# A change to a kernel

A Trainium2 kernel in raw Bass. Each change is traced through the code before it is run; then its result is given, and at the end why.

## The inputs

From the reference program:

~~~python
kernel_name = 'mk_vit_tower_cls_d1_tok_img512_r4_ab0b83'
~~~

The reference program's inputs, by name, type and shape:

~~~text
x: float32 [64, 3, 224, 224]
cls_tok: float32 [1, 1, 128]
L0_tok_conv_w: float32 [768, 128]
L0_tok_conv_b: float32 [128]
L0_tok_cls_token: float32 [1, 1, 128]
L0_tok_pos_embed: float32 [1, 197, 128]
L0_tok_ln1_w: float32 [4, 128]
L0_tok_ln1_b: float32 [4, 128]
L0_tok_qkv_w: float32 [4, 128, 384]
L0_tok_qkv_b: float32 [4, 384]
L0_tok_proj_w: float32 [4, 128, 128]
L0_tok_proj_b: float32 [4, 128]
L0_tok_ln2_w: float32 [4, 128]
L0_tok_ln2_b: float32 [4, 128]
L0_tok_fc1_w: float32 [4, 128, 256]
L0_tok_fc1_b: float32 [4, 256]
L0_tok_fc2_w: float32 [4, 256, 128]
L0_tok_fc2_b: float32 [4, 128]
L0_tok_norm_w: float32 [128]
L0_tok_norm_b: float32 [128]
L0_attn_Wq: float32 [128, 128]
L0_attn_Wk: float32 [128, 128]
L0_attn_Wv: float32 [128, 128]
L0_attn_Wo: float32 [128, 128]
L0_attn_pW1: float32 [64, 1]
L0_attn_pb1: float32 [64]
L0_attn_pW2: float32 [1, 64]
L0_attn_pb2: float32 [1]
L0_ffn_Wq: float32 [128, 1024]
L0_ffn_bq: float32 [1024]
L0_ffn_keys: float32 [8, 2, 64, 64]
L0_ffn_w_down: float32 [4096, 128]
L0_ffn_w_up: float32 [4096, 128]
~~~

## The kernel

This version passes the check below. Parts that the changes do not touch are left out, as marked.

~~~python
from contextlib import ExitStack
import concourse.bass as bass
from concourse import mybir
ALU = mybir.AluOpType
ACT = mybir.ActivationFunctionType
AX = mybir.AxisListType
F32 = mybir.dt.float32
DIM = 128
HEADS = 8
HD = DIM // HEADS
HID = 256
PATCHES = 196
TOK = PATCHES + 1
C = 99
W = 2 * C
KC = 3 * 16 * 16 // 128
G = 4
EPS = 1e-5
# ... lines 19 to 25 left out
class Count:
    made = []
    def __init__(self, sem, per):
        self.sem, self.per = sem, per
        Count.made.append(self)
    def after(self, it, k):
        return it * self.per + (k + 1)
# ... lines 33 to 93 left out
def build_tower(nc, ctx, B, DEPTH, x_in, base_in, convw_in, layer_in, h, ident):
    NG = B // G
    sb = lambda name, shape: ctx.enter_context(nc.sbuf_tensor(name, shape, F32))
    sem = lambda name: ctx.enter_context(nc.semaphore(name))
# ... lines 98 to 140 left out
    with ExitStack() as c2:
        sb = lambda name, shape, dt=F32: c2.enter_context(nc.sbuf_tensor(name, shape, dt))
        wts = sb("wts", [128, 2, NW])
        identb = sb("identb", [128, 128], BF16)
        stats = sb("stats", [C, 2, G, 2, 6])
        mv = sb("mv", [C, 2, G, 2, 2])
        rstd = sb("rstd", [C, 2, G, 2])
# ... lines 148 to 165 left out
        bank = lambda name, p=128: c2.enter_context(nc.psum_tensor(name, [p, 512], F32))
# ... lines 167 to 169 left out
        WK = [bank(f"WK{i}") for i in range(3)]
# ... lines 171 to 181 left out
        filled = sem("filled")
        stats_done = [sem(f"stats_done{n}") for n in range(2)]
        mv_done = [sem(f"mv_done{n}") for n in range(2)]
        veps_done = [sem(f"veps_done{n}") for n in range(2)]
# ... lines 186 to 190 left out
        s_ready, s_taken, st_ready, st_taken = (sem(x) for x in ("s_ready", "s_taken", "st_ready", "st_taken"))
# ... lines 192 to 196 left out
        def upto(eng, semaphore, count):
            if count > 0:
                eng.wait_ge(semaphore, count)
# ... lines 200 to 279 left out
            def scores(n, j, p):
                if p == 0 and j % 2 == 0:
                    upto(pe, stacked[j // 2], 16 * 2 * len(QPARTS) * (n + 1))
                upto(pe, s_taken, 4 * number(n, j) + p)
                for hh in range(2):
                    for qc in range(2):
                        mm = nc.tensor.matmul(S[:, hh, qc * W:qc * W + W], qs[0:STACK, n % 2, 2 * p + hh, j, qc * C:qc * C + C],
                                              ks[0:STACK, n % 2, 2 * p + hh, j, :], start=True, stop=True)
                mm.then_inc(s_ready, 1)
# ... lines 289 to 390 left out
            def exps(n, j, p):
                upto(act, st_ready, 4 * number(n, j) + p + 1)
                if p == 0:
                    upto(act, av_half, number(n, j))
                if p == 2:
                    upto(act, av_ready, number(n, j))
                A.activation(probs[:, p].rearrange("p h k w -> p h (k w)"), ST[:, :, 0:2 * W], ACT.Exp,
                             scale=float(HD) ** -0.5).then_inc(st_taken, 1)
# ... lines 399 to 418 left out
            def copy_out(n, j):
                upto(act, av_ready, number(n, j) + 1)
                if number(n, j) >= 2:
                    ready(act, "turn", *divmod(number(n, j) - 2, G))
                A.copy(oraw[:, j % 2].rearrange("p h w -> p (h w)"), AV[:, 0:2 * W]).then_inc(av_taken, 1)
# ... lines 424 to 450 left out
        def _(dve):
            V = nc.vector
            def statistics(n, norm, a):
                for j in (2 * a, 2 * a + 1):
                    for c in range(2):
                        V.bn_stats(stats[:, norm, j, c, :], h[:, img(n) + j, c, :]).then_inc(stats_done[norm], 1)
# ... lines 457 to 462 left out
            def normalise(n, norm, a):
                upto(dve, rstd_done[norm], n + 1)
                for j in (2 * a, 2 * a + 1):
                    for c in range(2):
                        zz = V.tensor_scalar(z[:, norm, j, c, :], h[:, img(n) + j, c, :], mv[:, norm, j, c, 0:1],
                                             rstd[:, norm, j, c:c + 1], ALU.subtract, ALU.mult)
                    zz.then_inc(z_done[norm], 1)
# ... lines 470 to 548 left out
            def deviations(n, norm):
                upto(pool, mv_done[norm], n + 1)
                P.tensor_scalar(rstd[:, norm], mv[:, norm, :, :, 1], EPS, None, ALU.add).then_inc(veps_done[norm], 1)
                upto(pool, veps_done[norm], n + 1)
                P.tensor_tensor(rstd[:, norm], rstd[:, norm], neghalf[:], ALU.pow).then_inc(rstd_done[norm], 1)
# ... lines 554 to 587 left out
def build_norm(nc, B, normw_in, cls_in, h):
    with ExitStack() as ctx:
        sb = lambda name, shape: ctx.enter_context(nc.sbuf_tensor(name, shape, F32))
        sem = lambda name: ctx.enter_context(nc.semaphore(name))
        wb = sb("norm_wb", [C, 2, DIM])
        stats = sb("n_stats", [C, G, 2, 6])
        mv = sb("n_mv", [C, G, 2, 2])
        rstd = sb("n_rstd", [C, G, 2])
        neghalf = sb("n_neghalf", [C, G, 2])
        z = sb("n_z", [C, 2, G, 2, DIM])
        loaded, spare, filled, cls_stored = sem("norm_loaded"), sem("n_spare"), sem("n_filled"), sem("cls_stored")
        stats_done = Count(sem("n_stats_done"), 2 * G)
        mv_done = Count(sem("n_mv_done"), 1)
        veps_done = Count(sem("n_veps_done"), 1)
# ... lines 602 to 614 left out
        def _(dve):
            def statistics(it, img):
                for j in range(G):
                    for c in range(2):
                        nc.vector.bn_stats(stats[:, j, c, :], h[:, img + j, c, :]).then_inc(stats_done.sem, 1)
                dve.wait_ge(stats_done.sem, stats_done.after(it, 2 * G))
                dve.sem_inc(spare, 1)
                for j in range(G):
                    for c in range(2):
                        agg = nc.vector.bn_aggr(mv[:, j, c, :], stats[:, j, c, :])
                agg.then_inc(mv_done.sem, 1)
# ... lines 626 to 658 left out
SEG = 2 * HEADS
ROWS = HEADS * W
AT = -(-ROWS // 128)
AU = -(-AT // 2)
def build_attention(nc, B, attw_in, h, ident, tokens):
# ... lines 664 to 667 left out
    with ExitStack() as ctx:
        sb = lambda name, shape: ctx.enter_context(nc.sbuf_tensor(name, shape, F32))
        sem = lambda name: ctx.enter_context(nc.semaphore(name))
        wts = sb("a_wts", [128, ANW])
        stats = sb("a_stats", [C, 2, 6])
        mv = sb("a_mv", [C, 2, 2])
        rstd = sb("a_rstd", [C, 2])
        nmean = sb("a_nmean", [C, 2])
# ... lines 676 to 678 left out
        zT = sb("a_zT", [128, W])
# ... lines 680 to 685 left out
        top = sb("a_top", [128, AT, 24])
# ... lines 687 to 692 left out
        OT = ctx.enter_context(nc.psum_tensor("a_OT", [128, 512], F32))
# ... lines 694 to 699 left out
        loaded, spare, filled = sem("a_loaded"), sem("a_spare"), sem("a_filled")
        tokens_stored = sem("a_tokens_stored")
        stats_done = Count(sem("a_stats_done"), 2)
        mv_done = Count(sem("a_mv_done"), 1)
        nmean_done = Count(sem("a_nmean_done"), 1)
        veps_done = Count(sem("a_veps_done"), 1)
        rstd_done = Count(sem("a_rstd_done"), 1)
        shift_done = Count(sem("a_shift_done"), 1)
# ... lines 708 to 729 left out
        added = Count(sem("a_added"), 1)
# ... lines 731 to 734 left out
        def upto(eng, count, n, k):
            eng.wait_ge(count.sem, count.after(n, k))
# ... lines 737 to 819 left out
        def _(act):
            def normalise(n, img):
                upto(act, shift_done, n, 1)
                act.sem_inc(spare, 1)
                for c in range(2):
                    zz = nc.scalar.activation(z[:, c, :], h[:, img, c, :], ACT.Identity, scale=rstd[:, c:c + 1],
                                              bias=shift[:, c:c + 1])
                zz.then_inc(z_done.sem, 1)
# ... lines 828 to 837 left out
            def magnitudes(n, par):
                for u in range(AU):
                    upto(act, scores_ready, n, u + 1)
                    for t in tiles_of[u]:
                        r = rows[t]
                        ab = nc.scalar.activation(mag[0:r, par, t, :], SC[u % 2][0:r, t % 2 * W:t % 2 * W + W], ACT.Abs,
                                                  accum_out=total[0:r, par, t:t + 1])
# ... lines 845 to 877 left out
        def _(dve):
            V = nc.vector
# ... lines 880 to 883 left out
            def statistics(n):
                upto(dve, stats_done, n, 2)
                upto(dve, shift_done, n, 0)
                dve.sem_inc(spare, 1)
                for c in range(2):
                    agg = V.bn_aggr(mv[:, c, :], stats[:, c, :])
                agg.then_inc(mv_done.sem, 1)
# ... lines 891 to 935 left out
            V.memset(v[:], 0.0).then_inc(filled, 1)
            V.memset(mag[:, :, AT - 1, :], 0.0).then_inc(filled, 1)
            V.memset(left[:, :, AT - 1, :], 0.0).then_inc(filled, 1)
            V.memset(total[:, :, AT - 1:AT], 0.0).then_inc(filled, 1)
            V.memset(top[:, AT - 1, :], 0.0).then_inc(filled, 1)
            dve.wait_ge(filled, 6)
# ... lines 942 to 945 left out
            with steps(dve) as it:
                for k in range(UNROLL):
# ... lines 948 to 950 left out
                    hp = h[:, bass.ds(n, 1), :, :].rearrange("p i c d -> p (i c d)")
                    V.tensor_tensor(hp, hp, PR[:, 0:2 * DIM], ALU.add).then_inc(added.sem, 1)
                    upto(dve, added, n, 1)
                    dve.sem_inc(spare, 1)
        @block.gpsimd
        def _(pool):
            def deviations(n):
                upto(pool, mv_done, n, 1)
                upto(pool, z_done, n, 0)
                pool.sem_inc(spare, 1)
                nc.gpsimd.tensor_scalar(nmean[:], mv[:, :, 0], -1.0, None, ALU.mult).then_inc(nmean_done.sem, 1)
                nc.gpsimd.tensor_scalar(rstd[:], mv[:, :, 1], EPS, None, ALU.add).then_inc(veps_done.sem, 1)
                upto(pool, veps_done, n, 1)
                nc.gpsimd.tensor_tensor(rstd[:], rstd[:], neghalf[:], ALU.pow).then_inc(rstd_done.sem, 1)
                upto(pool, nmean_done, n, 1)
                upto(pool, rstd_done, n, 1)
                nc.gpsimd.tensor_tensor(shift[:], nmean[:], rstd[:], ALU.mult).then_inc(shift_done.sem, 1)
            def weigh(n, par):
                upto(pool, coef_done, n, 4)
                upto(pool, cleared, n, 6)
                pool.sem_inc(spare, 1)
                nc.gpsimd.tensor_tensor(wgt[:], mag[:, par], left[:, par], ALU.subtract).then_inc(kept.sem, 1)
                upto(pool, kept, n, 1)
                nc.gpsimd.tensor_tensor(wgt[:], wgt[:], small[:, 3:4, :].rearrange("p o s -> p s o").to_broadcast([128, AT, W]),
                                        ALU.mult).then_inc(scaled.sem, 1)
            nc.gpsimd.memset(neghalf[:], -0.5).then_inc(filled, 1)
            pool.wait_ge(filled, 6)
# ... lines 978 to 987 left out
FK = 64
TK = 8
NP = 32
TP = 128
STEP = 2 * TP
TG = 32
TL = 2
TURN = 4
# ... lines 996 to 1002 stand in the diff
    BF16 = mybir.dt.bfloat16
    U32 = mybir.dt.uint32
    R = SEG * TK
    T = B * W
    NS = -(-T // STEP)
# ... lines 1008 to 1010 left out
    with ExitStack() as ctx:
        sb = lambda name, shape, dt=F32: ctx.enter_context(nc.sbuf_tensor(name, shape, dt))
        sem = lambda name: ctx.enter_context(nc.semaphore(name))
        bank = lambda name: ctx.enter_context(nc.psum_tensor(name, [128, 512], F32))
        wd = sb("f_wd", [DIM, NP, 128])
        wu = sb("f_wu", [128, NP, DIM])
        wc = sb("f_wc", [128, 2 * HEADS * FK])
        bias = sb("f_bias", [3, 2 * HEADS * FK], BF16)
        ones = sb("f_ones", [3, TP], BF16)
# ... lines 1020 to 1027 stand in the diff
        neghalf = sb("f_neghalf", [TP, 2])
        z = sb("f_z", [TP, 2, DIM])
        zT = sb("f_zT", [128, 2, STEP])
        sc = sb("f_sc", [TP, 2, 2, HEADS, 2, FK])
        top = sb("f_top", [TP, SEG, 2, TK])
        topi = sb("f_topi", [TP, TK, 2, 2, HEADS], U32)
# ... lines 1034 to 1042 left out
        got = sb("f_got", [TP, 2, R])
        even = sb("f_even", [TP, R], BF16)
        odd = sb("f_odd", [TP, R])
        cols = sb("f_cols", [TP, 2, R], BF16)
        wcol = sb("f_wcol", [TP, R])
        wparts = sb("f_wparts", [TP, 3, R], BF16)
# ... lines 1049 to 1077 stand in the diff
        shift_done = Count(sem("f_shift_done"), 1)
        z_done = Count(sem("f_z_done"), 1)
        z_turned = Count(sem("f_z_turned"), 1)
        z_taken = Count(sem("f_z_taken"), 1)
        s_ready = Count(sem("f_s_ready"), 4)
        s_taken = Count(sem("f_s_taken"), 4)
        cols_done = Count(sem("f_cols_done"), 1)
        idx_ready = Count(sem("f_idx_ready"), 1)
        idx_taken = Count(sem("f_idx_taken"), 2)
        diff_done = Count(sem("f_diff_done"), 1)
        exp_done = Count(sem("f_exp_done"), 1)
        inner_ready = Count(sem("f_inner_ready"), NP // 2)
        inner_taken = Count(sem("f_inner_taken"), NP // 2)
        hot_done = Count(sem("f_hot_done"), GROUPS)
        hotc_done = Count(sem("f_hotc_done"), GROUPS)
        hotp_done = Count(sem("f_hotp_done"), GROUPS)
        aa_ready = [Count(sem(f"f_aa_ready{i}"), UNITS // 2) for i in range(2)]
        aa_taken = [Count(sem(f"f_aa_taken{i}"), UNITS // 2) for i in range(2)]
        half_weighed = Count(sem("f_half_weighed"), 1)
        out_ready = Count(sem("f_out_ready"), 1)
        added = Count(sem("f_added"), 1)
        start(nc)
        def upto(eng, count, it, k):
            eng.wait_ge(count.sem, count.after(it, k))
# ... lines 1102 to 1104 left out
        with ExitStack() as c2:
            qt = c2.enter_context(nc.sbuf_tensor("f_qt", [FK, 2 * HEADS, DIM], F32))
            kt = c2.enter_context(nc.sbuf_tensor("f_kt", [FK, 2 * HEADS, FK], F32))
            bt = c2.enter_context(nc.sbuf_tensor("f_bt", [FK, 2 * HEADS, TP], F32))
# ... lines 1109 to 1116 left out
            def _(sp):
                sp.dma_start(qt[:], ffnq_in).then_inc(loaded, 16)
                sp.dma_start(kt[:], ffnk_in).then_inc(loaded, 16)
                sp.dma_start(bt[:], ffnb_in).then_inc(loaded, 16)
# ... lines 1121 to 1124 left out
                for k in range(3):
                    sp.dma_start(bias[k:k + 1, :], bparts[0:1, k, :]).then_inc(bias_loaded, 16)
                sp.wait_ge(bias_loaded, 48)
            @block.tensor
            def _(pe):
                pe.wait_ge(loaded, 48)
                for n in range(2):
                    for s in range(8):
                        mm = nc.tensor.matmul(IN[n][:, s * FK:s * FK + FK], qt[:, 8 * n + s, :], kt[:, 8 * n + s, :],
                                              start=True, stop=True)
# ... lines 1135 to 1150 stand in the diff
                nc.vector.memset(ones[:], 1.0).then_inc(filled, 1)
                for a in range(TK):
                    nc.vector.memset(places8[:, a, 0:R], float(RANK0 + TK * a))
                    last = nc.vector.memset(places8[:, a, R:2 * R], float(a))
                last.then_inc(filled, 1)
                nc.vector.tensor_copy(identb[:], ident[:]).then_inc(filled, 1)
                dve.wait_ge(comp_taken, 4)
# ... lines 1158 to 1166 left out
                dve.wait_ge(split, 5)
        hot = sb("f_hot", [128, 2, TG // TL, 128, TL], BF16)
        act_in = sb("f_act", [128, 2, NP, STEP])
        hotp = sb("f_hotp", [128, 2, TG // TL, 3, NP, TL], BF16)
        block = ctx.enter_context(nc.Block())
        @block.sync
# ... lines 1173 to 1180 stand in the diff
                    sp.wait_ge(stored[n % 2], 16 * (n // 2))
                sp.dma_start(hr[:, n % 2], rows(tokens, n)).then_inc(hr_loaded[n % 2], 16)
            def store(n):
                upto(sp, added, n, 1)
                if n == NS - 1:
                    sp.wait_ge(stored[(n - 1) % 2], 16 * ((n - 1) // 2 + 1))
                sp.dma_start(rows(out, n), hr[:, n % 2]).then_inc(stored[n % 2], 16)
            load_x(0)
            load_x(1)
            for n in range(NS):
                load_r(n)
                if n + 2 < NS:
                    load_x(n + 2)
                if n:
                    store(n - 1)
            store(NS - 1)
            for p in range(2):
                sp.wait_ge(stored[p], 16 * (NS // 2))
        @block.tensor
        def _(pe):
            def turn_z(fr):
                if not isinstance(fr, int) or fr >= 2:
                    upto(pe, idx_taken, fr - 2, 2)
                elif fr == 1:
                    upto(pe, s_taken, 0, 4)
                upto(pe, z_done, fr, 1)
                for c in range(2):
                    mm = nc.tensor.transpose(WK[:, c * TP:c * TP + TP], z[:, c, :], ident[:])
                mm.then_inc(z_turned.sem, 1)
            def scores(fr, par, k):
                upto(pe, z_taken, fr, 1)
# ... lines 1212 to 1219 stand in the diff
                upto(pe, split_step, fr, 5)
                wk = WK[:].bitcast(BF16)
                for k in range(2):
                    mm = nc.tensor.transpose(wk[:, k * TP:k * TP + TP], cols[:, k, :], identb[:])
                for k in range(3):
                    mm = nc.tensor.transpose(wk[:, (2 + k) * TP:(3 + k) * TP], wparts[:, k, :], identb[:])
                mm.then_inc(idx_ready.sem, 1)
            def inner(fr, par, some):
                for k in some:
                    if k >= 2:
                        upto(pe, inner_taken, fr, k - 1)
                    else:
                        upto(pe, inner_taken, fr, 0)
                        upto(pe, z_taken, fr, 1)
                    for m in range(2):
                        mm = nc.tensor.matmul(IN[k % 2][:, m * STEP:m * STEP + STEP], wd[:, 2 * k + m, :], zT[:, par, :],
                                              start=True, stop=True)
                    mm.then_inc(inner_ready.sem, 1)
            def weights(n, u):
                g, slot = u // 2, u % 2
                upto(pe, hot_done, n, g + 1)
                upto(pe, aa_taken[slot], n, u // 2)
                for t in range(UNIT):
# ... lines 1243 to 1249 stand in the diff
            def project(n, par, c):
                if c == 0:
# ... lines 1252 to 1262 stand in the diff
            for fr in range(2):
                turn_z(fr)
                for k in range(4):
                    scores(fr, fr, k)
            inner(0, 0, range(NP // 2))
            for n, pair, par, has1, has2, behind in steps(pe):
                if behind:
# ... lines 1270 to 1286 stand in the diff
        def _(act):
            def normalise(fr, par):
                upto(act, shift_done, fr, 1)
                act.sem_inc(spare, 1)
                for c in range(2):
# ... lines 1292 to 1297 stand in the diff
            def copy_scores(fr, par, k):
                c, f = k // 2, k % 2
                upto(act, s_ready, fr, k + 1)
                nc.scalar.copy(sc[:, par, c, 4 * f:4 * f + 4].rearrange("p h s k -> p (h s k)"), WK[:]).then_inc(s_taken.sem, 1)
            def relu(fr, par, some):
                for k in some:
                    upto(act, inner_ready, fr, k + 1)
                    nc.scalar.activation(act_in[:, par, 2 * k:2 * k + 2, :].rearrange("p n w -> p (n w)"), IN[k % 2][:],
                                         ACT.Relu).then_inc(inner_taken.sem, 1)
            def copy_cols(fr, par):
                upto(act, idx_ready, fr, 1)
                wk = WK[:].bitcast(BF16)
                nc.scalar.copy(idx[:, par], wk[:, 0:2 * TP].rearrange("p (n t) -> p n t", n=2)).then_inc(idx_taken.sem, 1)
# ... lines 1311 to 1350 stand in the diff
            segs = [(c, hd, side) for c in range(2) for hd in range(HEADS) for side in range(2)]
            n_step = [0]
            def mark(ins):
                n_step[0] = n_step[0] % dve_step.per + 1
                ins.then_inc(dve_step.sem, 1)
            def met(fr):
                upto(dve, dve_step, fr, n_step[0])
                dve.sem_inc(spare, 1)
# ... lines 1359 to 1385 stand in the diff
                dve.sem_inc(spare, 1)
                for s in range(SEG):
                    last = V.max(best[:, s, :], pairs[:, s].rearrange("p a b -> p (a b)"))
                last.then_inc(pairs_found.sem, 1)
            def pair_numbers(fr):
                upto(dve, pairs_found, fr, 1)
                dve.sem_inc(spare, 1)
                for s in range(SEG):
                    last = V.max_index(besti[:, s // HEADS, :, s % HEADS], best[:, s, :], pairs[:, s].rearrange("p a b -> p (a b)"))
# ... lines 1395 to 1409 left out
            def numbers_at_ranks(fr):
                upto(dve, topf_done, fr, 1)
                met(fr)
                mark(V.tensor_tensor(pick[:].rearrange("p a (e k h) -> p (a e) k h", k=TK, h=HEADS),
                                     same[:].rearrange("p a (e k h) -> p (a e) k h", k=TK, h=HEADS),
                                     topf[:].rearrange("p a d c h -> p (a d c) h").rearrange("p e (o h) -> p e o h", o=1
                                                                                            ).to_broadcast([TP, 4 * TK, TK, HEADS]),
                                     ALU.mult))
# ... lines 1418 to 1439 stand in the diff
                V.tensor_scalar(cols[:, 1, :], even[:], -float(EVEN0), 0.5, ALU.add, ALU.mult)
                met(fr)
                V.scalar_tensor_tensor(cols[:, 0, :], odd[:], float(FK), got[:, 0],
                                       ALU.mult, ALU.add).then_inc(cols_done.sem, 1)
            def spread(x, k):
                return x.rearrange("p (a o l) -> p a o l", o=1, l=TL).to_broadcast([128, TG // TL, k, TL])
            def hot_group(n, par, g):
                t0 = g * TG
# ... lines 1448 to 1457 left out
                dve.sem_inc(spare, 1)
                upto(dve, hotc_done, n, g + 1)
                e = 3 * t0 // TL
                V.tensor_tensor(hotp[:, g % 2], hotc[:].rearrange("p o a n l -> p a o n l").to_broadcast([128, TG // TL, 3, NP, TL]),
                                part[:, par].rearrange("p a k l -> p (a k) l")[:, e:e + 3 * TG // TL].rearrange(
                                    "p (e o) l -> p e o l", o=1).to_broadcast([128, 3 * TG // TL, NP, TL]).rearrange(
                                        "p (a k) n l -> p a k n l", k=3),
                                ALU.mult).then_inc(hotp_done.sem, 1)
# ... lines 1466 to 1494 stand in the diff
            second_ranks(0)
            compare_ranks(0)
            numbers_at_ranks(0)
            add_up(0)
            places(0)
# ... lines 1500 to 1561 stand in the diff
                P.tensor_tensor(wrest[:, 0], wcol[:], wparts[:, 0], ALU.subtract).then_inc(split_step.sem, 1)
                upto(pool, split_step, fr, 2)
                pool.sem_inc(spare, 1)
                P.tensor_copy(wparts[:, 1], wrest[:, 0]).then_inc(split_step.sem, 1)
                upto(pool, split_step, fr, 3)
                P.tensor_tensor(wrest[:, 1], wrest[:, 0], wparts[:, 1], ALU.subtract).then_inc(split_step.sem, 1)
                upto(pool, split_step, fr, 4)
                pool.sem_inc(spare, 1)
                P.tensor_copy(wparts[:, 2], wrest[:, 1]).then_inc(split_step.sem, 1)
# ... lines 1571 to 1599 stand in the diff
        ident = ctx.enter_context(nc.sbuf_tensor("ident", [128, 128], F32))
        ident_loaded = ctx.enter_context(nc.semaphore("ident_loaded"))
        with ExitStack() as c1:
            h = c1.enter_context(nc.sbuf_tensor("h", [C, B, 2, DIM], F32))
            with nc.Block() as block:
                @block.sync
                def _(sp):
                    sp.dma_start(ident[:], ident_in).then_inc(ident_loaded, 16)
# ... lines 1608 to 1649 left out
    for hd in range(HEADS):
# ... lines 1651 to 1675 left out
~~~

## The check

Each version is built for the chip and then run in the instruction-level simulator with its race detector on. The run must end, and the outputs must be finite and agree with the reference within bounds. A version can fail by a data race, a semaphore race, a deadlock, NaN or inf, wrong values, a read of memory that it has not written, or a refusal by the build. The simulator fills memory that was never written with NaN and refuses most reads of bytes that still belong to an earlier tile.

## Change 1, to the kernel above

~~~diff
--- before.py
+++ after.py
@@ -996,7 +996,6 @@
 GROUPS = TP // TG
 UNIT = 16
 UNITS = TP // UNIT
-INNER = (0, 2, 4, 6, 8, 10, 13, 16)
 RANK0 = 1032
 EVEN0 = 258
 def build_ffn(nc, B, ffnq_in, ffnk_in, ffnb_in, iota_in, wdown_in, wup_in, tokens, out, ident):
@@ -1020,8 +1019,9 @@
         iota = sb("f_iota", [128, 128, TL], BF16)
         hx = sb("f_hx", [TP, 2, 2, DIM])
         hr = sb("f_hr", [TP, 2, 2, DIM])
-        stats = sb("f_stats", [TP, 2, 6])
-        mv = sb("f_mv", [TP, 2, 2])
+        junk = sb("f_junk", [TP, DIM])
+        sums = sb("f_sums", [TP, 2])
+        squares = sb("f_squares", [TP, 2])
         rstd = sb("f_rstd", [TP, 2])
         nmean = sb("f_nmean", [TP, 2])
         shift = sb("f_shift", [TP, 2])
@@ -1049,29 +1049,30 @@
         wrest = sb("f_wrest", [TP, 2, R])
         identb = sb("f_identb", [128, 128], BF16)
         ex = sb("f_ex", [TP, 3, SEG, TK])
-        esum = sb("f_esum", [TP, 2, SEG])
+        esum = sb("f_esum", [TP, SEG, TK])
         idx = sb("f_idx", [128, 2, 2, TP], BF16)
         part = sb("f_part", [128, 2, TP // TL, 3, TL], BF16)
         hotc = sb("f_hotc", [128, 1, TG // TL, NP, TL], BF16)
         WK = bank("f_WK")
         IN = [bank(f"f_IN{i}") for i in range(2)]
-        AA = [[bank(f"f_AA{s}{c}") for c in range(2)] for s in range(2)]
+        AA = [ctx.enter_context(nc.psum_tensor(f"f_AA{s}", [128, 2, 512], F32)) for s in range(2)]
         OT = bank("f_OT")
         loaded, big_loaded, spare, filled = sem("f_loaded"), sem("f_big_loaded"), sem("f_spare"), sem("f_filled")
         comp_ready, comp_taken = sem("f_comp_ready"), sem("f_comp_taken")
         hx_loaded = [sem(f"f_hx_loaded{p}") for p in range(2)]
         hr_loaded = [sem(f"f_hr_loaded{p}") for p in range(2)]
         stored = [sem(f"f_stored{p}") for p in range(2)]
-        dve_step = Count(sem("f_dve_step"), 12)
+        dve_step = Count(sem("f_dve_step"), 10)
         best_found = Count(sem("f_best_found"), 1)
         paired = Count(sem("f_paired"), 1)
         pairs_found = Count(sem("f_pairs_found"), 1)
-        numbered = Count(sem("f_numbered"), 1)
+        numbered = Count(sem("f_numbered"), 2)
         topf_done = Count(sem("f_topf_done"), 1)
+        summed = Count(sem("f_summed"), 3)
         weights_done = Count(sem("f_weights_done"), 1)
         split_step = Count(sem("f_split_step"), 5)
-        stats_done = Count(sem("f_stats_done"), 2)
-        mv_done = Count(sem("f_mv_done"), 1)
+        sums_done = Count(sem("f_sums_done"), 1)
+        squares_done = Count(sem("f_squares_done"), 1)
         nmean_done = Count(sem("f_nmean_done"), 1)
         veps_done = Count(sem("f_veps_done"), 1)
         rstd_done = Count(sem("f_rstd_done"), 1)
@@ -1135,16 +1136,16 @@
                     mm.then_inc(comp_ready, 1)
                 for n in range(2):
                     for s in range(8):
-                        mm = nc.tensor.matmul(AA[0][n][:, s * FK:s * FK + FK], bt[:, 8 * n + s, :], kt[:, 8 * n + s, :],
+                        mm = nc.tensor.matmul(AA[0][:, n, s * FK:s * FK + FK], bt[:, 8 * n + s, :], kt[:, 8 * n + s, :],
                                               start=True, stop=True)
                     mm.then_inc(comp_ready, 1)
             @block.vector
             def _(dve):
                 for n in range(4):
                     dve.wait_ge(comp_ready, n + 1)
-                    src = (IN + AA[0])[n]
+                    src = (IN[0][:], IN[1][:], AA[0][:, 0], AA[0][:, 1])[n]
                     dst = (wc, bc)[n // 2]
-                    nc.vector.tensor_copy(dst[:, (n % 2) * 512:(n % 2) * 512 + 512], src[:]).then_inc(comp_taken, 1)
+                    nc.vector.tensor_copy(dst[:, (n % 2) * 512:(n % 2) * 512 + 512], src).then_inc(comp_taken, 1)
                 dve.wait_ge(big_loaded, 48)
                 nc.vector.tensor_copy(iota[:], numbers[:].rearrange("p (i o) -> p i o", o=1).to_broadcast([128, 128, TL])
                                       ).then_inc(filled, 1)
@@ -1173,8 +1174,8 @@
         def _(sp):
             def load_x(n):
                 if n >= 2:
+                    upto(sp, squares_done, n - 2, 1)
                     upto(sp, z_done, n - 2, 1)
-                    upto(sp, mv_done, n - 2, 1)
                 sp.dma_start(hx[:, n % 2], rows(tokens, n)).then_inc(hx_loaded[n % 2], 16)
             def load_r(n):
                 if n >= 2:
@@ -1212,8 +1213,12 @@
                 if k:
                     upto(pe, s_taken, fr, k)
                 c, f = k // 2, k % 2
-                nc.tensor.matmul(WK[:], zT[:, par, c * TP:c * TP + TP], wc[:, 512 * f:512 * f + 512], start=True, stop=False)
-                nc.tensor.matmul(WK[:], ones[:], bias[:, 512 * f:512 * f + 512], start=False, stop=True).then_inc(s_ready.sem, 1)
+                for q in range(2):
+                    nc.tensor.matmul(WK[:, 256 * q:256 * q + 256], zT[:, par, c * TP:c * TP + TP],
+                                     wc[:, 512 * f + 256 * q:512 * f + 256 * q + 256], start=True, stop=False)
+                    mm = nc.tensor.matmul(WK[:, 256 * q:256 * q + 256], ones[:],
+                                          bias[:, 512 * f + 256 * q:512 * f + 256 * q + 256], start=False, stop=True)
+                mm.then_inc(s_ready.sem, 1)
             def turn_cols(fr, behind):
                 upto(pe, s_taken, behind, 4)
                 upto(pe, cols_done, fr, 1)
@@ -1243,7 +1248,7 @@
                     tt = slot * UNIT + t
                     for pt in range(3):
                         for c in range(2):
-                            mm = nc.tensor.matmul(AA[slot][c][:, t * NP:t * NP + NP], hot[64 * c:64 * c + 64, g % 2, tt // TL, :, tt % TL],
+                            mm = nc.tensor.matmul(AA[slot][:, c, t * NP:t * NP + NP], hot[64 * c:64 * c + 64, g % 2, tt // TL, :, tt % TL],
                                                   hotp[64 * c:64 * c + 64, g % 2, tt // TL, pt, :, tt % TL],
                                                   start=(pt == 0), stop=(pt == 2))
                 mm.then_inc(aa_ready[slot].sem, 1)
@@ -1252,11 +1257,13 @@
                     upto(pe, aa_taken[0], n, aa_taken[0].per)
                     upto(pe, half_weighed, n, 1)
                     upto(pe, added, n, 0)
+                    pe.wait_ge(hr_loaded[par], 16 * (n // 2 + 1))
                 else:
                     upto(pe, aa_taken[1], n, aa_taken[1].per)
+                nc.tensor.matmul(OT[:, c * DIM:c * DIM + DIM], ident[:], hr[:, par, c, :], start=True, stop=False)
                 for k in range(NP):
                     mm = nc.tensor.matmul(OT[:, c * DIM:c * DIM + DIM], act_in[:, par, k, c * TP:c * TP + TP], wu[:, k, :],
-                                          start=(k == 0), stop=(k == NP - 1))
+                                          start=False, stop=(k == NP - 1))
                 if c == 1:
                     mm.then_inc(out_ready.sem, 1)
             pe.wait_ge(big_loaded, 48)
@@ -1270,17 +1277,38 @@
                     project(n - 1, 1 - par, 0)
                 turn_cols(n, n + 1 if has1 else n)
                 if behind:
-                    inner(n, par, range(INNER[-2], INNER[-1]))
                     project(n - 1, 1 - par, 1)
-                for u in range(UNITS):
-                    weights(n, u)
-                    if has2:
-                        if u == 1:
-                            turn_z(n + 2)
-                        elif 2 <= u < 6:
-                            scores(n + 2, par, u - 2)
-                    if has1 and u >= 2:
-                        inner(n + 1, 1 - par, range(INNER[u - 2], INNER[u - 1]))
+                    inner(n, par, range(15, 16))
+                weights(n, 0)
+                weights(n, 1)
+                if has2:
+                    turn_z(n + 2)
+                if has1:
+                    inner(n + 1, 1 - par, range(0, 4))
+                weights(n, 2)
+                weights(n, 3)
+                if has2:
+                    scores(n + 2, par, 0)
+                if has1:
+                    inner(n + 1, 1 - par, range(4, 5))
+                if has2:
+                    scores(n + 2, par, 1)
+                if has1:
+                    inner(n + 1, 1 - par, range(5, 6))
+                if has2:
+                    scores(n + 2, par, 2)
+                if has1:
+                    inner(n + 1, 1 - par, range(6, 7))
+                if has2:
+                    scores(n + 2, par, 3)
+                weights(n, 4)
+                weights(n, 5)
+                if has1:
+                    inner(n + 1, 1 - par, range(7, 14))
+                weights(n, 6)
+                weights(n, 7)
+                if has1:
+                    inner(n + 1, 1 - par, range(14, 15))
             project(NS - 1, (NS - 1) % 2, 0)
             project(NS - 1, (NS - 1) % 2, 1)
         @block.scalar
@@ -1292,6 +1320,24 @@
                     zz = nc.scalar.activation(z[:, c, :], hx[:, par, c, :], ACT.Identity, scale=rstd[:, c:c + 1],
                                               bias=shift[:, c:c + 1])
                 zz.then_inc(z_done.sem, 1)
+            def add_rows(fr, par):
+                if fr:
+                    upto(act, nmean_done, fr - 1, 1)
+                for c in range(2):
+                    last = nc.scalar.activation(junk[:], hx[:, par, c, :], ACT.Identity, accum_out=sums[:, c:c + 1])
+                last.then_inc(sums_done.sem, 1)
+            def add_squares(fr, par):
+                upto(act, nmean_done, fr, 1)
+                if fr:
+                    upto(act, veps_done, fr - 1, 1)
+                act.sem_inc(spare, 1)
+                for c in range(2):
+                    last = nc.scalar.activation(junk[:], hx[:, par, c, :], ACT.Square, bias=nmean[:, c:c + 1],
+                                                accum_out=squares[:, c:c + 1])
+                last.then_inc(squares_done.sem, 1)
+            def copy_out(n, par):
+                upto(act, out_ready, n, 1)
+                nc.scalar.copy(hr[:, par].rearrange("p c d -> p (c d)"), OT[:, 0:2 * DIM]).then_inc(added.sem, 1)
             def copy_z(fr, par):
                 upto(act, z_turned, fr, 1)
                 nc.scalar.copy(zT[:, par, :], WK[:, 0:STEP]).then_inc(z_taken.sem, 1)
@@ -1311,40 +1357,59 @@
                 nc.scalar.copy(part[:, par].rearrange("p a k l -> p k a l"),
                                wk[:, 2 * TP:5 * TP].rearrange("p (k a l) -> p k a l", k=3, l=TL)).then_inc(idx_taken.sem, 1)
             def key_numbers(fr):
-                upto(act, numbered, fr, 1)
+                upto(act, numbered, fr, 2)
                 nc.scalar.copy(topf[:], topi[:]).then_inc(topf_done.sem, 1)
             def exps(fr):
                 upto(act, diff_done, fr, 1)
                 nc.scalar.activation(ex[:, 1], ex[:, 0], ACT.Exp).then_inc(exp_done.sem, 1)
             for fr in range(2):
                 act.wait_ge(hx_loaded[fr], 16)
+                add_rows(fr, fr)
+                add_squares(fr, fr)
                 normalise(fr, fr)
                 copy_z(fr, fr)
                 for k in range(4):
                     copy_scores(fr, fr, k)
+            act.wait_ge(hx_loaded[0], 32)
+            add_rows(2, 0)
+            add_squares(2, 0)
             key_numbers(0)
             exps(0)
             relu(0, 0, range(NP // 2))
             for n, pair, par, has1, has2, behind in steps(act):
                 copy_cols(n, par)
+                if has2:
+                    normalise(n + 2, par)
+                if n + 3 < NS:
+                    act.wait_ge(hx_loaded[1 - par], 16 * ((n + 3) // 2 + 1))
+                    add_rows(n + 3, 1 - par)
+                    add_squares(n + 3, 1 - par)
                 if behind:
-                    relu(n, par, range(INNER[-2], INNER[-1]))
+                    copy_out(n - 1, 1 - par)
+                    relu(n, par, range(15, 16))
                 if has2:
-                    act.wait_ge(hx_loaded[par], pair * 16 + 32)
-                    normalise(n + 2, par)
                     copy_z(n + 2, par)
-                if has1 and behind:
-                    upto(act, out_ready, n - 1, 1)
-                    act.sem_inc(spare, 1)
-                for u in range(2, UNITS):
-                    if has2 and 2 <= u < 6:
-                        copy_scores(n + 2, par, u - 2)
-                    if has1:
-                        if u == 2:
-                            key_numbers(n + 1)
-                        if u == UNITS - 1:
-                            exps(n + 1)
-                        relu(n + 1, 1 - par, range(INNER[u - 2], INNER[u - 1]))
+                if has1:
+                    relu(n + 1, 1 - par, range(0, 4))
+                if has2:
+                    copy_scores(n + 2, par, 0)
+                if has1:
+                    relu(n + 1, 1 - par, range(4, 5))
+                if has2:
+                    copy_scores(n + 2, par, 1)
+                if has1:
+                    relu(n + 1, 1 - par, range(5, 6))
+                if has2:
+                    copy_scores(n + 2, par, 2)
+                if has1:
+                    relu(n + 1, 1 - par, range(6, 7))
+                if has2:
+                    copy_scores(n + 2, par, 3)
+                if has1:
+                    key_numbers(n + 1)
+                    exps(n + 1)
+                    relu(n + 1, 1 - par, range(7, 15))
+            copy_out(NS - 1, (NS - 1) % 2)
         @block.vector
         def _(dve):
             V = nc.vector
@@ -1359,27 +1424,19 @@
             def then(ins, fr):
                 mark(ins)
                 met(fr)
-            def statistics(fr, par):
-                upto(dve, mv_done, fr, 0)
-                for c in range(2):
-                    V.bn_stats(stats[:, c, :], hx[:, par, c, :]).then_inc(stats_done.sem, 1)
-                upto(dve, stats_done, fr, 2)
-                upto(dve, shift_done, fr, 0)
-                dve.sem_inc(spare, 1)
-                for c in range(2):
-                    agg = V.bn_aggr(mv[:, c, :], stats[:, c, :])
-                agg.then_inc(mv_done.sem, 1)
             def best_keys(fr, par):
                 upto(dve, s_taken, fr, 4)
                 dve.sem_inc(spare, 1)
                 for c, hd, side in segs:
                     last = V.max(top[:, c * HEADS + hd, side, :], sc[:, par, c, hd, side, :])
                 last.then_inc(best_found.sem, 1)
-            def key_numbers(fr, par):
-                upto(dve, best_found, fr, 1)
-                dve.sem_inc(spare, 1)
-                for c, hd, side in segs:
-                    last = V.max_index(topi[:, :, side, c, hd], top[:, c * HEADS + hd, side, :], sc[:, par, c, hd, side, :])
+            def key_numbers(fr, par, c):
+                if c == 0:
+                    upto(dve, best_found, fr, 1)
+                    dve.sem_inc(spare, 1)
+                for hd in range(HEADS):
+                    for side in range(2):
+                        last = V.max_index(topi[:, :, side, c, hd], top[:, c * HEADS + hd, side, :], sc[:, par, c, hd, side, :])
                 last.then_inc(numbered.sem, 1)
             def best_pairs(fr):
                 upto(dve, paired, fr, 1)
@@ -1418,22 +1475,11 @@
             def add_up(fr):
                 met(fr)
                 mark(V.tensor_tensor(half[:, 0:4], pick[:, 0:4], pick[:, 4:8], ALU.add))
-                upto(dve, exp_done, fr, 1)
-                V.tensor_reduce(esum[:, 0, :], ex[:, 1], axis=AX.X, op=ALU.add).then_inc(dve_step.sem, 1)
-                n_step[0] += 1
-                upto(dve, dve_step, fr, n_step[0] - 1)
+                met(fr)
                 mark(V.tensor_tensor(half[:, 4:6], half[:, 0:2], half[:, 2:4], ALU.add))
-                upto(dve, dve_step, fr, n_step[0] - 1)
-                V.reciprocal(esum[:, 1, :], esum[:, 0, :]).then_inc(dve_step.sem, 1)
-                n_step[0] += 1
-                upto(dve, dve_step, fr, n_step[0] - 1)
+                met(fr)
                 mark(V.tensor_tensor(got[:].rearrange("p d r -> p (d r)"), half[:, 4], half[:, 5], ALU.add))
             def places(fr):
-                upto(dve, dve_step, fr, n_step[0] - 1)
-                V.tensor_tensor(wcol[:].rearrange("p (c k h) -> p c h k", c=2, k=TK),
-                                ex[:, 1].rearrange("p (c h) k -> p c h k", c=2),
-                                esum[:, 1, :].rearrange("p (c h o) -> p c h o", c=2, o=1).to_broadcast([TP, 2, HEADS, TK]),
-                                ALU.mult).then_inc(weights_done.sem, 1)
                 met(fr)
                 then(V.tensor_scalar(even[:], got[:, 1], EVEN0 - 0.5, None, ALU.add), fr)
                 mark(V.scalar_tensor_tensor(odd[:], got[:, 1], float(EVEN0), even[:], ALU.add, ALU.subtract))
@@ -1466,29 +1512,22 @@
                 V.tensor_tensor(hot[:, g % 2], spread(idx[:, par, 0, t0:t0 + TG], 128),
                                 iota[:].rearrange("p (o n) l -> p o n l", o=1).to_broadcast([128, TG // TL, 128, TL]),
                                 ALU.is_equal).then_inc(hot_done.sem, 1)
-            def weigh(n, par, u, some=(0, 1)):
+            def weigh(n, par, u, lo=0, hi=2):
                 slot, t0 = u % 2, u * UNIT
                 if u == 0:
                     upto(dve, inner_taken, n, NP // 2)
                 upto(dve, aa_ready[slot], n, u // 2 + 1)
-                for c in some:
-                    sl = act_in[:, par, :, c * TP + t0:c * TP + t0 + UNIT]
-                    last = V.tensor_tensor(sl, sl, AA[slot][c][:].rearrange("p (t n) -> p n t", n=NP), ALU.mult)
-                if c == 1:
+                sl = act_in[:, par].rearrange("p n (c t) -> p n c t", c=2)[:, :, lo:hi, t0:t0 + UNIT]
+                last = V.tensor_tensor(sl, sl, AA[slot][:, lo:hi, :].rearrange("p c (t n) -> p n c t", n=NP), ALU.mult)
+                if hi == 2:
                     last.then_inc(aa_taken[slot].sem, 1)
-                elif u == UNITS - 1:
+                else:
                     last.then_inc(half_weighed.sem, 1)
-            def add_back(n, par):
-                upto(dve, out_ready, n, 1)
-                hp = hr[:, par].rearrange("p c d -> p (c d)")
-                V.tensor_tensor(hp, hp, OT[:, 0:2 * DIM], ALU.add).then_inc(added.sem, 1)
             dve.wait_ge(filled, 5)
             dve.wait_ge(big_loaded, 48)
-            for fr in range(2):
-                dve.wait_ge(hx_loaded[fr], 16)
-                statistics(fr, fr)
             best_keys(0, 0)
-            key_numbers(0, 0)
+            key_numbers(0, 0, 0)
+            key_numbers(0, 0, 1)
             best_pairs(0)
             pair_numbers(0)
             first_ranks(0)
@@ -1500,62 +1539,72 @@
             assert n_step[0] == dve_step.per, n_step
             for n, pair, par, has1, has2, behind in steps(dve):
                 fr, other = n + 1, 1 - par
-                if has2:
-                    dve.wait_ge(hx_loaded[par], pair * 16 + 32)
-                    statistics(n + 2, par)
                 if has1:
                     best_keys(fr, other)
+                    key_numbers(fr, other, 0)
                 hot_group(n, par, 0)
-                if has1:
-                    key_numbers(fr, other)
                 hot_group(n, par, 1)
-                if behind:
-                    dve.wait_ge(hr_loaded[other], pair * 16 + 16 * par)
-                    add_back(n - 1, other)
                 weigh(n, par, 0)
                 weigh(n, par, 1)
-                hot_group(n, par, 2)
+                if has1:
+                    key_numbers(fr, other, 1)
                 weigh(n, par, 2)
                 weigh(n, par, 3)
+                hot_group(n, par, 2)
                 if has1:
                     best_pairs(fr)
-                hot_group(n, par, 3)
                 weigh(n, par, 4)
                 weigh(n, par, 5)
                 if has1:
                     pair_numbers(fr)
-                weigh(n, par, 6, (0,))
+                hot_group(n, par, 3)
                 if has1:
                     first_ranks(fr)
-                weigh(n, par, 6, (1,))
-                if has1:
                     second_ranks(fr)
                     compare_ranks(fr)
-                weigh(n, par, 7, (0,))
+                weigh(n, par, 6)
+                weigh(n, par, 7, 0, 1)
+                weigh(n, par, 7, 1, 2)
                 if has1:
                     numbers_at_ranks(fr)
-                weigh(n, par, 7, (1,))
-                if has1:
                     add_up(fr)
                     places(fr)
-            dve.wait_ge(hr_loaded[(NS - 1) % 2], 16 * (NS // 2))
-            add_back(NS - 1, (NS - 1) % 2)
         @block.gpsimd
         def _(pool):
-            def deviations(n):
-                upto(pool, mv_done, n, 1)
+            def means(n):
+                upto(pool, sums_done, n, 1)
                 upto(pool, z_done, n, 0)
                 pool.sem_inc(spare, 1)
-                nc.gpsimd.tensor_scalar(nmean[:], mv[:, :, 0], -1.0, None, ALU.mult).then_inc(nmean_done.sem, 1)
-                nc.gpsimd.tensor_scalar(rstd[:], mv[:, :, 1], EPS, None, ALU.add).then_inc(veps_done.sem, 1)
+                nc.gpsimd.tensor_scalar(nmean[:], sums[:], -1.0 / DIM, None, ALU.mult).then_inc(nmean_done.sem, 1)
+            def deviations(n):
+                upto(pool, squares_done, n, 1)
+                nc.gpsimd.tensor_scalar(rstd[:], squares[:], 1.0 / DIM, EPS, ALU.mult, ALU.add).then_inc(veps_done.sem, 1)
                 upto(pool, veps_done, n, 1)
                 nc.gpsimd.tensor_tensor(rstd[:], rstd[:], neghalf[:], ALU.pow).then_inc(rstd_done.sem, 1)
                 upto(pool, nmean_done, n, 1)
                 upto(pool, rstd_done, n, 1)
                 nc.gpsimd.tensor_tensor(shift[:], nmean[:], rstd[:], ALU.mult).then_inc(shift_done.sem, 1)
+            def soft_weights(fr):
+                P = nc.gpsimd
+                upto(pool, exp_done, fr, 1)
+                e = ex[:, 1]
+                P.tensor_tensor(esum[:, :, 0:4], e[:, :, 0:4], e[:, :, 4:8], ALU.add).then_inc(summed.sem, 1)
+                upto(pool, summed, fr, 1)
+                P.tensor_tensor(esum[:, :, 4:6], esum[:, :, 0:2], esum[:, :, 2:4], ALU.add).then_inc(summed.sem, 1)
+                upto(pool, summed, fr, 2)
+                P.tensor_tensor(esum[:, :, 6:7], esum[:, :, 4:5], esum[:, :, 5:6], ALU.add).then_inc(summed.sem, 1)
+                upto(pool, summed, fr, 3)
+                if fr:
+                    upto(pool, split_step, fr - 1, 5)
+                P.tensor_tensor(wcol[:].rearrange("p (c k h) -> p c h k", c=2, k=TK),
+                                e.rearrange("p (c h) k -> p c h k", c=2),
+                                esum[:, :, 6:7].rearrange("p (c h) o -> p c h o", c=2).to_broadcast([TP, 2, HEADS, TK]),
+                                ALU.divide).then_inc(weights_done.sem, 1)
             def split_weights(fr):
                 P = nc.gpsimd
                 upto(pool, weights_done, fr, 1)
+                if fr:
+                    upto(pool, idx_ready, fr - 1, 1)
                 pool.sem_inc(spare, 1)
                 P.tensor_copy(wparts[:, 0], wcol[:]).then_inc(split_step.sem, 1)
                 upto(pool, split_step, fr, 1)
@@ -1571,29 +1620,32 @@
             def pair_up(fr, gated):
                 upto(pool, best_found, fr, 1)
                 if gated:
-                    upto(pool, hot_done, fr - 1, 1)
+                    upto(pool, hot_done, fr - 1, 2)
                 nc.gpsimd.tensor_tensor(pairs[:],
                                         top[:, :, 0, :].rearrange("p s (a o) -> p s a o", o=1).to_broadcast([TP, SEG, TK, TK]),
                                         top[:, :, 1:2, :].to_broadcast([TP, SEG, TK, TK]), ALU.add).then_inc(paired.sem, 1)
-            def differences(fr, gated):
+            def differences(fr):
                 upto(pool, pairs_found, fr, 1)
-                if gated:
-                    upto(pool, hot_done, fr - 1, GROUPS)
                 nc.gpsimd.tensor_tensor(ex[:, 0], best[:], best[:, :, 0:1].to_broadcast([TP, SEG, TK]),
                                         ALU.subtract).then_inc(diff_done.sem, 1)
             nc.gpsimd.memset(neghalf[:], -0.5).then_inc(filled, 1)
             pool.wait_ge(filled, 5)
-            deviations(0)
-            deviations(1)
+            for fr in range(3):
+                means(fr)
+                deviations(fr)
             pair_up(0, False)
-            differences(0, False)
+            differences(0)
+            soft_weights(0)
+            split_weights(0)
             for n, pair, par, has1, has2, behind in steps(pool):
-                split_weights(n)
-                if has2:
-                    deviations(n + 2)
+                if n + 3 < NS:
+                    means(n + 3)
+                    deviations(n + 3)
                 if has1:
                     pair_up(n + 1, True)
-                    differences(n + 1, True)
+                    differences(n + 1)
+                    soft_weights(n + 1)
+                    split_weights(n + 1)
 def build(nc, B, DEPTH, x_in, base_in, convw_in, layer_in, ident_in, normw_in, cls_in, attw_in, ffnq_in, ffnk_in, ffnb_in, iota_in, wdown_in, wup_in, out):
     tokens = nc.dram_tensor("tokens", (B * W, DIM), F32).ap()
     with ExitStack() as ctx:
~~~

### Trace

1. The hunks, in order.
- Constants: `INNER` goes.
- SBUF: `stats`, `mv` become `junk`, `sums`, `squares`; `esum` becomes [TP, SEG, TK].
- PSUM: the four `AA` banks become two tensors of two banks each.
- Counts: `dve_step` 12 to 10, `numbered` 1 to 2, new `summed` (3), `sums_done`, `squares_done`; `stats_done`, `mv_done` go.
- Setup: indexing of `AA[0]`.
- Sync: `load_x` waits `squares_done` in place of `mv_done`.
- PE: scores in halves, `AA[slot][:, c]`, `project` adds `hr` through `ident` into `OT`, new schedule.
- ACT: `add_rows`, `add_squares`, `copy_out`, new schedule.
- DVE: `statistics`, `add_back` and softmax go; `weigh` spans both banks; new schedule.
- Pool: `means`, `deviations`, `soft_weights`, changed gates and order.

2. Count convention. `after` returns `it * per + (k + 1)`, while `upto(sp, added, n, 1)` means "n+1 increments". The uses fit a start value of 1 on every Count. The body of `start` is left out, but every printed pair fits that offset. So `upto(eng, X, n, 0)` means n increments of a per-1 Count.

3. Setup and `AA`. A [128, 2, 512] F32 tensor is 4 KiB per partition, two banks, with each `c` in its own bank. A matmul writes `t * NP:t * NP + NP` inside bank `c`, at most 512 columns. Setup sources are four 512-column slices as before. The bank count is still WK 1, IN 2, AA 4, OT 1, which is 8.

4. `weigh` operands. `in1` is `AA[slot][:, lo:hi, :]` viewed `p n c t`: strides 1, 512, 32, three free dims; `sl` has the same shape [128, 32, hi-lo, 16]. One input is in PSUM and one in SBUF, within the Trainium skill's PSUM page limit of one PSUM tensor input. `aa_taken` is incremented once per unit; for u=7 the first call increments `half_weighed` and the second `aa_taken`. Counts agree with `UNITS // 2` per slot.

5. Scores in halves. Each half opens with `start=True`, which clears the bits of the whole bank. Does half 1 spoil half 0? Half 0 has already run its second matmul, and data is not cleared, only bits. It closes.

6. `project`. The first matmul, `ident[:]` by `hr[:, par, c, :]`, has `start=True`; the rest accumulate. At c=1 the start clears bits, but the c=0 sum is complete. `hr` is written by `load_r(n)`, and PE waits `hr_loaded[par]` at `16 * (n // 2 + 1)`. `copy_out` overwrites `hr` only after `out_ready`. `OT` reuse is covered by `upto(pe, added, n, 0)`.

7. Normalisation values. `sums` is the row sum, `nmean = -sums/128`, `squares` sums `(x + nmean)^2`, and `rstd = (squares/128 + EPS)^-0.5`. `sums` is rewritten after `nmean_done` of the previous frame, `squares` after `veps_done`. `shift` and `nmean` are rewritten only after `z_done(n, 0)`. `junk` is written by successive ACT instructions without a wait, and nothing reads it; ScalarE is strict FIFO by the skill, which does not say how the race detector treats two such writes. A small doubt remains.

8. `hx` reuse: `load_x(n)` waits `squares_done(n-2)` and `z_done(n-2)`. `add_rows` lies before `add_squares`, which is behind `nmean_done` and hence `sums_done`. All three readers are covered.

9. Pool chain. `soft_weights(fr)` waits `exp_done(fr)`, each `summed` step is waited before the next, and `wcol` is rewritten after `split_step(fr-1, 5)`. `split_weights` rewrites `wparts` only after `idx_ready(fr-1)`. `ex[:, 1]` for n+1 is written by ACT after `diff_done(n+1)`, issued by Pool after `weights_done(n)` was waited. `topi` is rewritten on DVE after `numbers_at_ranks` has waited `topf_done`. No fault shows here.

10. Prologue. ACT does frames 0 and 1, then `act.wait_ge(hx_loaded[0], 32)`, which needs `load_x(2)`. SP issues `load_x(0)`, `load_x(1)`, `load_r(0)`, `load_x(2)`; the last waits `squares_done(0)`, `z_done(0)`, met by `normalise(0)`. Then `add_squares(2)` needs `nmean_done(2)`; Pool `means(2)` needs two `z_done`, met. The prologue runs through.

11. ACT trip n=0, par=0: `copy_cols(0)`, `normalise(2)`, then `hx_loaded[1]` at `16 * (3 // 2 + 1)` = 32, which needs `load_x(3)`. SP's trip 0 ends with no store (`if n:`). SP's trip 1 is `load_r(1)` with no wait, then `load_x(3)`, waiting `z_done(1)` and `squares_done(1)`, both met. Trip 0 proceeds.

12. ACT trip n=1, par=1: is the wait for frame 4 reachable? ACT runs `copy_cols(1)`, `normalise(3)`, then `act.wait_ge(hx_loaded[1 - par], 16 * ((n + 3) // 2 + 1))`, which is `hx_loaded[0]` at 48. That counts `load_x(0)`, `load_x(2)` and `load_x(4)`. Only after it comes `if behind: copy_out(n - 1, 1 - par)`, that is `copy_out(0)`.

SP's order: trip 1 is `load_r(1)`, `load_x(3)`, `store(0)`; trip 2 is `load_r(2)`, `load_x(4)`, `store(1)`. So `load_x(4)` stands behind `store(0)`, whose first line is `upto(sp, added, n, 1)`: one increment of `added`. It also stands behind `load_r(2)`, which waits `stored[0]` at 16, the completion of that same store.

13. Who increments `added`? The DVE `add_back` is removed, and the only remaining increment is in `copy_out`. `copy_out(0)` is on ACT behind the wait for 48. So ACT waits for `load_x(4)`; SP waits at `store(0)` for `added`; `added` waits for ACT. Each engine's own stream is in program order, so neither can pass its wait.

14. Can an escape exist? `steps` is left out, but `behind` guards `project(n - 1, ...)` and the last `copy_out(NS - 1, ...)` stands after the loop, so `copy_out(0)` belongs to trip 1. `n + 3 < NS` holds at n=1 whenever NS is at least 5. NS itself comes from a left-out B; with W = 198 and STEP = 256, any B of 6 or more gives it. The prologue's three unconditional frames and the pipeline depth suit a longer run. In the version before, ACT in trip n waited only for `load_x(n + 2)`, which SP issues before `store(n - 1)`, so no cycle was closed there.

15. Weighing. Operands, banks, values and the other gates hold in the printed lines. The doubt over `junk` is only possible and concerns the detector. The cycle between ACT's `hx_loaded` wait, SP's `store(0)` and `copy_out(0)` is met on every schedule in trip 1. The forecast is a hang, with SP waiting on `added` and ACT on `hx_loaded[0]`.

Verdict before the run: it deadlocks (chance of passing: 5 in 100).

### Result

The version was refused by the build.

~~~text
AssertionError: tensor_tensor on nc.gpsimd: divide with in0 dt.float32, in1 dt.float32 and out dt.float32 has no Pool-engine datapath: with a floating-point out the Pool engine runs only pow, or add, subtract and mult on floating-point inputs (neuron-cc: NCC_IBIR766 "the Pool engine only supports pow/add/subtract/mult for float TensorTensor", or NCC_IXCG966 / NCC_IXCG083 when in0 is a 32- or 64-bit integer); use nc.vector.tensor_tensor
  line 1665, in build: build_ffn(nc, B, ffnq_in, ffnk_in, ffnb_in, iota_in, wdown_in, wup_in, tokens, out.rearrange("b p d -> (b p) d"), ident)
  line 1572, in build_ffn: @block.gpsimd
  line 1638, in _: soft_weights(0)
  line 1599, in soft_weights: P.tensor_tensor(wcol[:].rearrange("p (c k h) -> p c h k", c=2, k=TK),
~~~

## Trying a fix

The message refuses `ALU.divide` on `nc.gpsimd`: with a float output the Pool engine runs only pow, add, subtract and mult. Lines 1638 and 1599 lead to the `wcol` write in `soft_weights(0)`, which the change moved to Pool; no other printed Pool call divides. The repair must supply the quotient there: `neghalf` gives `esum` column 6 to the power -0.5, its square is the reciprocal, and a mult remains. The two steps raise `summed` from 3 to 5. Going back to DVE would undo the move. The refusal hid the cycle of steps 12 and 13, which the patch also mends: SP has to issue `load_x(n + 3)` in its trip n, before `store(n - 1)`, because ACT now reads frame n + 3 in trip n.

~~~diff
--- before.py
+++ after.py
@@ -1069,5 +1069,5 @@
         numbered = Count(sem("f_numbered"), 2)
         topf_done = Count(sem("f_topf_done"), 1)
-        summed = Count(sem("f_summed"), 3)
+        summed = Count(sem("f_summed"), 5)
         weights_done = Count(sem("f_weights_done"), 1)
         split_step = Count(sem("f_split_step"), 5)
@@ -1189,8 +1189,9 @@
             load_x(0)
             load_x(1)
+            load_x(2)
             for n in range(NS):
                 load_r(n)
-                if n + 2 < NS:
-                    load_x(n + 2)
+                if n + 3 < NS:
+                    load_x(n + 3)
                 if n:
                     store(n - 1)
@@ -1595,4 +1596,10 @@
                 P.tensor_tensor(esum[:, :, 6:7], esum[:, :, 4:5], esum[:, :, 5:6], ALU.add).then_inc(summed.sem, 1)
                 upto(pool, summed, fr, 3)
+                P.tensor_tensor(esum[:, :, 7:8], esum[:, :, 6:7],
+                                neghalf[:, 0:1].rearrange("p (s o) -> p s o", o=1).to_broadcast([TP, SEG, 1]),
+                                ALU.pow).then_inc(summed.sem, 1)
+                upto(pool, summed, fr, 4)
+                P.tensor_tensor(esum[:, :, 6:7], esum[:, :, 7:8], esum[:, :, 7:8], ALU.mult).then_inc(summed.sem, 1)
+                upto(pool, summed, fr, 5)
                 if fr:
                     upto(pool, split_step, fr - 1, 5)
@@ -1600,5 +1607,5 @@
                                 e.rearrange("p (c h) k -> p c h k", c=2),
                                 esum[:, :, 6:7].rearrange("p (c h) o -> p c h o", c=2).to_broadcast([TP, 2, HEADS, TK]),
-                                ALU.divide).then_inc(weights_done.sem, 1)
+                                ALU.mult).then_inc(weights_done.sem, 1)
             def split_weights(fr):
                 P = nc.gpsimd
~~~

Every operation of `soft_weights` is now one that the message allows, and column 7 of `esum` was free, so no space is added. The sum lies between 1 and 8, so the power is harmless. `load_x(n + 3)` waits only for frame n + 1, which ACT finishes in trip n - 1, and `load_r(n)` needs only `store(n - 2)`; the cycle opens. The risks left are the detector's view of `junk` and an unseen wait in the left-out lines. Chance of passing: 73 in 100.

The patched version failed with a data race.

~~~text
RaceCondition: Single-core race (core 0)
WRITE(f_junk) without proper synchronization with prior op WRITE(f_junk) which is Activation instruction #4661, but this WRITE is only synchronized with Activation instructions through #4660.
Prior Instruction I-99726 : ACT Activation wait:S[f_hx_loaded0]>=16 out=[dt.float32@f_junk_set:[[128, 128], [1, 128]], dt.float32@f_sums_set:[[2, 128], [1, 1]]] in=[dt.float32@f_hx_set:[[512, 128], [1, 128]], 0, 1, 0] func=ActivationFunctionType.Identity 
Current Instruction I-99727 : ACT Activation out=[dt.float32@f_junk_set:[[128, 128], [1, 128]], dt.float32@f_sums_set+1:[[2, 128], [1, 1]]] in=[dt.float32@f_hx_set+128:[[512, 128], [1, 128]], 0, 1, 0] func=ActivationFunctionType.Identity  update:S[f_sums_done]++1
~~~

### A second try, on top of the first

The build now accepts `soft_weights`, so the first fault is gone; an earlier race, which the refusal hid, now shows. The message names `f_junk`: instruction #4661, with output column 0 of `f_sums`, and the next ACT instruction, column 1, both write it, and the second is synchronised only through #4660. These are c = 0 and c = 1 of `add_rows`, the change's loop over one `junk`; step 7 left this doubt open. `add_squares` repeats the slip. The repair needs a wait between the two writes, at no space: each call increments `sums_done` or `squares_done`, both of 2 per frame, and c = 1 waits for the first. The readers then wait for 2. Between the functions `nmean_done` and `normalise`'s `shift_done` already order the writes. A second half for `junk` would cost 512 bytes per partition.

~~~diff
--- before.py
+++ after.py
@@ -1072,6 +1072,6 @@
         weights_done = Count(sem("f_weights_done"), 1)
         split_step = Count(sem("f_split_step"), 5)
-        sums_done = Count(sem("f_sums_done"), 1)
-        squares_done = Count(sem("f_squares_done"), 1)
+        sums_done = Count(sem("f_sums_done"), 2)
+        squares_done = Count(sem("f_squares_done"), 2)
         nmean_done = Count(sem("f_nmean_done"), 1)
         veps_done = Count(sem("f_veps_done"), 1)
@@ -1175,5 +1175,5 @@
             def load_x(n):
                 if n >= 2:
-                    upto(sp, squares_done, n - 2, 1)
+                    upto(sp, squares_done, n - 2, 2)
                     upto(sp, z_done, n - 2, 1)
                 sp.dma_start(hx[:, n % 2], rows(tokens, n)).then_inc(hx_loaded[n % 2], 16)
@@ -1326,6 +1326,8 @@
                     upto(act, nmean_done, fr - 1, 1)
                 for c in range(2):
-                    last = nc.scalar.activation(junk[:], hx[:, par, c, :], ACT.Identity, accum_out=sums[:, c:c + 1])
-                last.then_inc(sums_done.sem, 1)
+                    if c:
+                        upto(act, sums_done, fr, 1)
+                    nc.scalar.activation(junk[:], hx[:, par, c, :], ACT.Identity,
+                                         accum_out=sums[:, c:c + 1]).then_inc(sums_done.sem, 1)
             def add_squares(fr, par):
                 upto(act, nmean_done, fr, 1)
@@ -1334,7 +1336,8 @@
                 act.sem_inc(spare, 1)
                 for c in range(2):
-                    last = nc.scalar.activation(junk[:], hx[:, par, c, :], ACT.Square, bias=nmean[:, c:c + 1],
-                                                accum_out=squares[:, c:c + 1])
-                last.then_inc(squares_done.sem, 1)
+                    if c:
+                        upto(act, squares_done, fr, 1)
+                    nc.scalar.activation(junk[:], hx[:, par, c, :], ACT.Square, bias=nmean[:, c:c + 1],
+                                         accum_out=squares[:, c:c + 1]).then_inc(squares_done.sem, 1)
             def copy_out(n, par):
                 upto(act, out_ready, n, 1)
@@ -1574,10 +1577,10 @@
         def _(pool):
             def means(n):
-                upto(pool, sums_done, n, 1)
+                upto(pool, sums_done, n, 2)
                 upto(pool, z_done, n, 0)
                 pool.sem_inc(spare, 1)
                 nc.gpsimd.tensor_scalar(nmean[:], sums[:], -1.0 / DIM, None, ALU.mult).then_inc(nmean_done.sem, 1)
             def deviations(n):
-                upto(pool, squares_done, n, 1)
+                upto(pool, squares_done, n, 2)
                 nc.gpsimd.tensor_scalar(rstd[:], squares[:], 1.0 / DIM, EPS, ALU.mult, ALU.add).then_inc(veps_done.sem, 1)
                 upto(pool, veps_done, n, 1)
~~~

Each second write of `junk` now follows a wait for the first, and across functions and frames the existing waits cover the rest. Both counts become 2 per frame, and their three outside waits, in `load_x`, `means` and `deviations`, are raised to match; the space is unchanged. ACT waits only on its own earlier instruction, so no cycle is added. The run stopped early, so a later race or a wrong order elsewhere in the new schedule remains possible. Chance of passing: 71 in 100.

The patched version passed the check.

The patched version passed; it was not run on a chip. The refusal and the race were each seen to go. No run showed the cycle of steps 12 and 13, so the earlier `load_x(n + 3)` is not proven needed. The patch cures the refusal and keeps the sum and the quotient of the softmax on Pool. Nothing reads `junk`, so no output depended on the order of its two writes: the second try's wait between them only satisfies the race detector. It gives up the back-to-back issue of the two calls in `add_rows` and in `add_squares`, and adds two Pool steps.

## Why change 1 failed

The operation rule comes from the build's message. Before the change `V.reciprocal` and an `ALU.mult` on `nc.vector` kept the quotient off Pool. The builder asserts as the instruction is emitted, before any simulation.

The race rule comes from the run: the detector wants a wait or an explicit drain that orders two writes of one engine to the same SBUF bytes, even where nothing reads the bytes. The matmuls of `project`, which add into the same columns of `OT` in PSUM, pass the check with no wait between them. The removed `statistics` wrote a separate slice for each `c`.

On a chip. The build refuses this version, so no program exists and nothing reaches a chip.

The trace in hindsight. Step 9 went wrong. It followed the waits of `soft_weights` and ended "No fault shows here" without asking whether `ALU.divide` is legal in `P.tensor_tensor` on F32. Step 15 repeated this with "Operands, banks, values and the other gates hold". The printed code gave a warning: the other printed Pool `tensor_tensor` calls use pow, add, subtract or mult, and the removed code kept its reciprocal on `nc.vector`.

Steps 12 to 14 describe a second fault that the printed order supports. It was not run by itself: the build stopped first, and the first try already moved `load_x(n + 3)` ahead of `store(n - 1)`. The patched version ran to its end. A build refusal ranks before any deadlock at run time, so step 15's forecast of a hang named the wrong failure.

Step 7's doubt over `junk` was right to raise, and step 15 set it aside as "only possible". The first try's run reported exactly those two writes.

To carry over. When a change puts arithmetic on Pool, check each `tensor_tensor` operation with a floating-point output against the set that the message allows (pow, add, subtract, mult) before tracing any semaphores. Then look for scratch bytes in SBUF that one engine writes twice with no wait that orders the two writes.
